# A change to a kernel

A Trainium2 kernel in raw Bass. Each change is traced through the code before it is run; then its result is given, and at the end why.

## The inputs

From the reference program:

~~~python
kernel_name = 'mk_flamingo_gated_d1_seqx_r2_539c44'
~~~

The reference program's inputs, by name, type and shape:

~~~text
x: float32 [16, 256, 2048]
ctx_4096: float32 [16, 256, 2048]
g_xattn: float32 [1]
g_ffn: float32 [1]
L0_xattn_Wq: float32 [256, 256]
L0_xattn_bq: float32 [256]
L0_xattn_Wk: float32 [256, 256]
L0_xattn_bk: float32 [256]
L0_xattn_Wv: float32 [256, 256]
L0_xattn_bv: float32 [256]
L0_xattn_Wo: float32 [256, 256]
L0_xattn_bo: float32 [256]
L0_ffn_router_weight: float32 [64, 2048]
L0_ffn_router_bias: float32 [64]
L0_ffn_expert_bias: float32 [64, 2048]
~~~

## The kernel

This version passes the check below. Parts that the changes do not touch are left out, as marked.

~~~python
from contextlib import ExitStack
import concourse.bass as bass
from concourse import mybir
F32 = mybir.dt.float32
F32R = mybir.dt.float32r
BF16 = mybir.dt.bfloat16
F16 = mybir.dt.float16
I32 = mybir.dt.int32
ALU = mybir.AluOpType
ACT = mybir.ActivationFunctionType
AX = mybir.AxisListType.X
P = 128
SUB = 32
HPG = 4
WINDOW = 16
LEFT = WINDOW // 2
KEYS = 48
CHUNK = 512
NB = CHUNK // SUB
HALF = NB // 2
UNITS = 4
EPS = 1e-5
NEG = -1e30
RSQRT_SEED = 0x5F3759DF
SCORE_SLOTS = 4
TOP = 2.0 ** 15
BLKS = NB + 1
WIN = CHUNK + SUB
def gated_window_attention_and_router(nc, x, ctx, g_xattn, g_ffn, wqT, bq, wkT, bk, wvT, bv, woT, bo,
                                      wrT, rbias, experts, out):
    B, C, T = x.shape
    G = C // P
    NCH = T // CHUNK
    N = B * NCH
    E = wrT.shape[1]
    TB = CHUNK // P
    HD = C // 8
    SCALE = float(HD) ** -0.5
    assert HD == SUB and G == 2 and NCH == 4 and HPG * HD == P and B % 2 == 0
    with ExitStack() as stack:
        def sb(name, shape, dt=F32):
            return stack.enter_context(nc.sbuf_tensor(name, shape, dt))
        def bank(name):
            return stack.enter_context(nc.psum_tensor(name, [P, 512], F32))
        def sem(name):
            return stack.enter_context(nc.semaphore(name))
# ... lines 47 to 52 left out
        c_sq = sb("c_sq", [P, G, CHUNK])
# ... lines 54 to 63 left out
        bias_o = sb("bo_col", [P, G])
# ... lines 65 to 75 left out
        x1 = [sb(f"x1_{i}", [P, G, T]) for i in range(2)]
        x1_t = sb("x1_t", [P, G, TB, P])
        wr = sb("wr", [P, T // P, E])
        ex_hi = sb("ex_hi", [2 * E, T], F32R)
        ex_lo = sb("ex_lo", [E + 2, T], F32R)
        ident = sb("ident", [P, P])
        ident_b = sb("ident_b", [P, P], BF16)
        all_ones = sb("all_ones", [P, P])
# ... lines 84 to 87 left out
        gate_a = sb("gate_a", [P, 1])
        gate_f = sb("gate_f", [P, 1])
        sq = sb("sq", [P, 2, NCH])
# ... lines 91 to 131 left out
        ps_r = bank("ps_r")
        def pair(name):
            return [sem(f"{name}{g}") for g in range(G)]
# ... lines 135 to 140 left out
        r_ld = sem("r_ld")
        sq0_ld = [sem(f"sq0_ld{i}") for i in range(NCH)]
        sq_ld = sem("sq_ld")
# ... lines 144 to 146 left out
        gate_rdy = sem("gate_rdy")
        woh_rdy = sem("woh_rdy")
        wol_rdy = sem("wol_rdy")
        sum_mm = sem("sum_mm")
        sum_rdy = sem("sum_rdy")
        sq_rdy = sem("sq_rdy")
# ... lines 153 to 162 left out
        ex_rdy = sem("ex_rdy")
# ... lines 164 to 217 left out
        def done(per, b, c, off, i):
            return b * (per * NCH) + (per * (c + off) + i + 1)
        def nth(b, c, off):
            return done(1, b, c, off, 0)
        def live(b, c, off):
            return 0 <= NCH * b + c + off < N
        def final(b, g, j):
            return (b + 1) * (NCH * G) + NCH * g + j + 1
        def finishing(b, c):
            return c >= 2 and seq(b - 1)
        def seq(b):
            return 0 <= b < B
        def need(eng, s, value):
            if value > 0:
                eng.wait_ge(s, value)
        def walk(step):
            for n in range(-2, N + NCH):
                step(n // NCH, n % NCH, (n // NCH) % 2)
        def place(c, off):
            return (c + off) % NCH, (c + off) // NCH
        def parity(c, off, par):
            return (par + (c + off) // NCH) % 2
        def cols(ch):
            return slice(ch * CHUNK, (ch + 1) * CHUNK)
        def head(h):
            return slice(SUB * h, SUB * (h + 1))
        def part(words, k):
            v = words.bitcast(F16)
            axes = " ".join(f"a{i}" for i in range(len(v.shape) - 1))
            return v.rearrange(f"{axes} (n k) -> {axes} n k", k=2)[..., k]
        OWN = slice(LEFT, LEFT + CHUNK)
        block = stack.enter_context(nc.Block())
        @block.sync
        def _(sp):
# ... lines 252 to 255 left out
            for ch in range(NCH):
                sp.dma_start(x1[0][:, :, cols(ch)],
                             ctx[0, :, cols(ch)].rearrange("(g p) t -> p g t", g=G)).then_inc(sq0_ld[ch], 16)
            sp.dma_start(wq_raw[:], wqT.rearrange("(g p) o -> p g o", g=G)).then_inc(w_ld, 16)
            sp.dma_start(att[:, :, 0:C], woT.rearrange("(g p) o -> p g o", g=G)).then_inc(w_ld, 16)
            sp.dma_start(bias_q[:], bq).then_inc(w_ld, 16)
            sp.dma_start(bias_o[:], bo).then_inc(w_ld, 16)
            sp.dma_start(gates[:, 0:1], g_xattn.partition_broadcast(P)).then_inc(w_ld, 16)
            sp.dma_start(gates[:, 1:2], g_ffn.partition_broadcast(P)).then_inc(w_ld, 16)
            sp.dma_start(c_in[:], ctx[0, :, cols(0)].rearrange("(g p) t -> p g t", g=G)).then_inc(ctx_in, 16)
            for ch in range(NCH):
                sp.dma_start(x_in[:, :, cols(ch)],
                             x[0, :, cols(ch)].rearrange("(g p) t -> p g t", g=G)).then_inc(x_ld[ch], 16)
            sp.dma_start(c_sq[:], ctx[1, :, cols(0)].rearrange("(g p) t -> p g t", g=G)).then_inc(sq_ld, 16)
            sp.dma_start(rb[:], rbias.partition_broadcast(P)).then_inc(r_ld, 16)
            sp.dma_start(wr[:], wrT.rearrange("(n p) e -> p n e", p=P)).then_inc(r_ld, 16)
            for half in range(2):
                sp.dma_start(x1[1][half * E:(half + 1) * E, 0, :], experts).then_inc(r_ld, 16)
            sp.wait_ge(sq_rdy, NCH + 1)
            sp.dma_start(c_sq[:], ctx[1, :, cols(1)].rearrange("(g p) t -> p g t", g=G)).then_inc(sq_ld, 16)
            def step(b, c, par):
                if live(b, c, 0):
                    turned, freed = nth(b, c, 0), nth(b, c, -1)
                    for g in range(G):
                        need(sp, vt_rdy[g], turned)
                        need(sp, av_mm[g], freed)
                        for h in range(HPG):
                            sp.dma_start(v_diag[head(h), g, :, head(h)],
                                         v_turn[head(h), g].rearrange("p (j d) -> p j d", d=SUB)).then_inc(vd_ld[g], 16)
                if live(b, c, 3) and live(b, c, 2):
                    ch, db = place(c, 3)
                    rows_in = ctx[b + db, :, cols(ch)].rearrange("(g p) t -> p g t", g=G)
                    need(sp, cl_rdy, nth(b, c, 2))
                    sp.dma_start(c_in[:], rows_in).then_inc(ctx_in, 16)
                if live(b, c, 8):
                    ch, db = place(c, 8)
                    rows_in = ctx[b + db, :, cols(ch)].rearrange("(g p) t -> p g t", g=G)
                    need(sp, sq_rdy, nth(b, c, 7))
                    sp.dma_start(c_sq[:], rows_in).then_inc(sq_ld, 16)
                if live(b, c, 0):
                    rows_in = x[b, :, cols(c)].rearrange("(g p) t -> p g t", g=G)
                    for g in range(G):
                        need(sp, x1_rdy[g], nth(b, c, -1))
                    sp.dma_start(x_res[:], rows_in).then_inc(res_in, 16)
                if live(b, c, 5) and live(b, c, 1):
                    ch, db = place(c, 5)
                    rows_in = x[b + db, :, cols(ch)].rearrange("(g p) t -> p g t", g=G)
                    need(sp, xl_rdy, nth(b, c, 1))
                    sp.dma_start(x_in[:, :, cols(ch)], rows_in).then_inc(x_ld[ch], 16)
                if finishing(b, c):
                    g = c - 2
                    rows_out = out[b - 1, g * P:(g + 1) * P, :]
                    need(sp, fin_rdy, final(b - 1, g, NCH - 1))
                    sp.dma_start(rows_out, x1[1 - par][:, g, :]).then_inc(out_st[g], 16)
            walk(step)
            for g in range(G):
                sp.wait_ge(out_st[g], 16 * (B + 1))
            sp.wait_ge(kv_ld, 16 * 4)
            sp.wait_ge(w_ld, 16 * 6)
            sp.wait_ge(r_ld, 16 * 4)
        @block.gpsimd
        def _(pool):
            pool.memset(ident[:], 0.0).then_inc(consts, 1)
            pool.memset(ident_b[:], 0.0).then_inc(consts, 1)
            pool.memset(mask[:], 0.0).then_inc(consts, 1)
            pool.memset(all_ones[:], 1.0).then_inc(consts, 1)
            pool.wait_ge(consts, 4)
            pool.affine_select(out=ident[:], in_=ident[:], compare_op=ALU.not_equal, fill=1.0, base=0,
# ... lines 324 to 327 left out
            for h in range(HPG):
                m = mask[head(h)]
                pool.affine_select(out=m, in_=m, compare_op=ALU.is_ge, fill=NEG, base=0,
                                   pattern=[[0, HALF], [1, KEYS]], channel_multiplier=-1).then_inc(consts, 1)
                pool.wait_ge(consts, 7 + 2 * h)
                pool.affine_select(out=m, in_=m, compare_op=ALU.is_ge, fill=NEG, base=WINDOW - 1,
                                   pattern=[[0, HALF], [-1, KEYS]], channel_multiplier=1).then_inc(consts, 1)
                pool.wait_ge(consts, 8 + 2 * h)
            pool.memset(prob[:], 0.0).then_inc(zeros, 1)
            pool.wait_ge(zeros, 2)
            pool.memset(ex_lo[E:E + 2, :].bitcast(F32), 1.0).then_inc(consts, 1)
            pool.wait_ge(consts, 15)
            def step(b, c, par):
                def halo(off):
                    ch, _ = place(c, off)
                    here = kv_win[(c + off) % 2][:].rearrange("p k g t -> p (k g) t")
                    there = kv_win[(c + off + 1) % 2][:].rearrange("p k g t -> p (k g) t")
                    if live(b, c, off + 1):
                        for g in range(G):
                            need(pool, kh_rdy[g], nth(b, c, off + 1))
                            need(pool, vl_rdy[g], nth(b, c, off + 1))
                        pool.tensor_tensor(pool_pad[:], ident[:, 0:1], ident[:, 0:1], ALU.mult)
                    if live(b, c, off) and ch < 3:
                        pool.tensor_copy(here[:, :, LEFT + CHUNK:], there[:, :, LEFT:SUB]).then_inc(halo_r, 1)
                    if live(b, c, off) and ch == 3:
                        pool.memset(here[:, :, LEFT + CHUNK:], 0.0).then_inc(halo_r, 1)
                    if live(b, c, off + 1) and ch < 3:
                        pool.tensor_copy(there[:, :, 0:LEFT], here[:, :, CHUNK:CHUNK + LEFT]).then_inc(halo_l, 1)
                    if live(b, c, off + 1) and ch == 3:
                        pool.memset(there[:, :, 0:LEFT], 0.0).then_inc(halo_l, 1)
                def attention_low(g):
                    need(pool, ah_rdy[g], nth(b, c, -1))
                    pool.tensor_tensor(att_lo[:, g], att[:, g], att_hi[:, g], ALU.subtract).then_inc(al_rdy[g], 1)
                def context_low():
                    need(pool, ch_rdy, nth(b, c, 2))
                    pool.tensor_tensor(c_lo[:], c_in[:], c_hi[:], ALU.subtract).then_inc(cl_rdy, 1)
                def x_low():
                    ch, _ = place(c, 1)
                    need(pool, xh_rdy, nth(b, c, 1))
                    pool.tensor_tensor(x_lo[:], x_in[:, :, cols(ch)], x_hi[:], ALU.subtract).then_inc(xl_rdy, 1)
                def residual(g):
                    ch, _ = place(c, -1)
                    rows = x1[parity(c, -1, par)][:, g, cols(ch)]
                    need(pool, ob_rdy[g], nth(b, c, -1))
                    need(pool, res_in, nth(b, c, -1) * 16)
                    pool.tensor_tensor(rows, rows, x_res[:, g], ALU.add).then_inc(x1_rdy[g], 1)
                def normalise(u):
                    need(pool, iv_rdy, done(UNITS, b, c, 0, u))
                    pool.tensor_tensor(score[:, u], score[:, u],
                                       p_inv[:, u, :].unsqueeze(2).to_broadcast([P, HALF, KEYS]),
                                       ALU.mult).then_inc(pm_rdy, 1)
                def low(u):
                    need(pool, ph_rdy, done(UNITS, b, c, 0, u))
                    pool.tensor_tensor(part(prob[:, u % 2], 1)[:, :, 0:KEYS], score[:, u],
                                       part(prob[:, u % 2], 0)[:, :, 0:KEYS], ALU.subtract).then_inc(pl_rdy, 1)
                def experts_split():
                    pool.wait_ge(r_ld, 16 * 4)
                    staged = x1[1][:, 0, :]
                    pool.tensor_copy(ex_hi[:], staged).then_inc(ex_rdy, 1)
                    pool.wait_ge(ex_rdy, 1)
                    pool.tensor_tensor(ex_lo[0:E], staged[0:E], ex_hi[0:E], ALU.subtract).then_inc(ex_rdy, 1)
                now, before = live(b, c, 0), live(b, c, -1)
                if live(b, c, 2):
                    context_low()
                if before:
                    attention_low(0)
                    attention_low(1)
                if now:
                    normalise(0)
                if live(b, c, 1):
                    x_low()
                if now:
                    low(0)
                    normalise(1)
                if before:
                    residual(0)
                    residual(1)
                if now:
                    normalise(2)
                    low(1)
                    normalise(3)
                    low(2)
                if live(b, c, 1) or live(b, c, 2):
                    halo(1)
                if now:
                    low(3)
                if b == -1 and c == 3:
                    experts_split()
            walk(step)
        @block.scalar
        def _(act):
            act.wait_ge(kv_ld, 16 * 4)
            act.activation(wkv_hi[:, 0], wkv_raw[:, 0], ACT.Copy).then_inc(wkh_rdy, 1)
            act.activation(x1_t[:, 0], wkv_raw[:, 1].rearrange("p g (k t) -> p (g k) t", t=P), ACT.Square,
                           accum_out=w_sq[:, 0:1]).then_inc(wsq_rdy, 1)
            act.activation(score[:, 0, 0, 0:G], bias_kv[:, 1], ACT.Square, accum_out=w_sq[:, 1:2]).then_inc(wsq_rdy, 1)
            for ch in range(NCH):
                rows = x1[0][:, :, cols(ch)]
                act.wait_ge(sq0_ld[ch], 16)
                act.activation(rows, rows, ACT.Square, accum_out=sq[:, 0, ch:ch + 1]).then_inc(sq_rdy, 1)
            def scale_weights(b, q):
                act.activation(wkv_hi[:, 1], wkv_raw[:, 1], ACT.Copy, scale=v_scale[q][:]).then_inc(wvh_rdy, 1)
            act.wait_ge(sc_step, 4)
            scale_weights(0, 0)
            act.wait_ge(zeros, 2)
            act.wait_ge(sc_rdy, 1)
            def first_queries():
                act.wait_ge(w_ld, 16 * 6)
                act.activation(gate_a[:], gates[:, 0:1], ACT.Tanh).then_inc(gate_rdy, 1)
                act.activation(gate_f[:], gates[:, 1:2], ACT.Tanh).then_inc(gate_rdy, 1)
                act.wait_ge(gate_rdy, 3)
                act.activation(wo_hi[:], att[:, :, 0:C], ACT.Copy).then_inc(woh_rdy, 1)
                act.wait_ge(ln1_rdy, 1)
                for g in range(G):
                    act.activation(wq_hi[:, g], wq_raw[:, g], ACT.Copy, scale=rs_in[:, g:g + 1]).then_inc(wqh_rdy, 1)
                act.wait_ge(sq_ld, 16)
                act.activation(c_sq[:], c_sq[:], ACT.Square, accum_out=sq[:, 1, 0:1]).then_inc(sq_rdy, 1)
            def step(b, c, par):
                def keys_high(g, off):
                    need(act, k_mm[g], nth(b, c, off))
                    need(act, s_mm, done(UNITS, b, c, off - 2, UNITS - 1))
                    need(act, halo_l, nth(b, c, off - 1))
                    act.activation(kv_win[(c + off) % 2][:, 0, g, OWN], ps_j[g][:], ACT.Identity,
                                   bias=bias_kv[:, 0, g:g + 1]).then_inc(kh_rdy[g], 1)
                def values_high(g):
                    need(act, v_mm[g], nth(b, c, 2))
                    need(act, vt_rdy[g], nth(b, c, 0))
                    need(act, halo_l, nth(b, c, 1))
                    act.activation(part(kv_win[c % 2][:, 1, g, OWN], 0), ps_j[g][:], ACT.Identity,
                                   bias=v_bias[parity(c, 2, par)][:, g:g + 1]).then_inc(vh_rdy[g], 1)
                def queries_high(g, off):
                    need(act, q_mm[g], nth(b, c, off))
                    need(act, s_mm, done(UNITS, b, c, off - 1, 2 * g + 1))
                    act.activation(q_col[:, g], ps_s[g][:], ACT.Identity,
                                   bias=bias_q[:, g:g + 1]).then_inc(qh_rdy[g], 1)
                def attention(g):
                    need(act, av_mm[g], nth(b, c, -1))
                    need(act, al_rdy[g], nth(b, c, -2))
                    act.activation(att[:, g], ps_a[g][:], ACT.Copy,
                                   scale=v_unscale[parity(c, -1, par)][:]).then_inc(ae_rdy[g], 1)
                def attention_high(g):
                    need(act, ae_rdy[g], nth(b, c, -1))
                    for i in range(G):
                        need(act, o_mm[i], nth(b, c, -2))
                    act.activation(att_hi[:, g], att[:, g], ACT.Copy).then_inc(ah_rdy[g], 1)
                def copy_rows(g, off):
                    need(act, t_mm[g], nth(b, c, off))
                    need(act, r_mm, nth(b, c, off - 1))
                    act.activation(x1_t[:, g], ps_t[:].rearrange("p (k t) -> p k t", k=TB), ACT.Copy).then_inc(xt_rdy[g], 1)
                def context_high():
                    need(act, ctx_in, nth(b, c, 2) * 16)
                    for g in range(G):
                        need(act, k_mm[g], nth(b, c, 1))
                    need(act, cl_rdy, nth(b, c, 1))
                    act.activation(c_hi[:], c_in[:], ACT.Copy).then_inc(ch_rdy, 1)
                def centre():
                    ch, db = place(c, 1)
                    need(act, x_ld[ch], (b + db + 1) * 16)
                    need(act, ln1_rdy, b + db + 1)
                    for g in range(G):
                        act.activation(x_in[:, g, cols(ch)], x_in[:, g, cols(ch)], ACT.Identity,
                                       bias=neg_mean_in[:, g:g + 1]).then_inc(xc_rdy, 1)
                def x_high():
                    ch, _ = place(c, 1)
                    need(act, xc_rdy, done(2, b, c, 1, 1))
                    for g in range(G):
                        need(act, q_mm[g], nth(b, c, 0))
                    act.activation(x_hi[:], x_in[:, :, cols(ch)], ACT.Copy).then_inc(xh_rdy, 1)
                def exponent(u):
                    need(act, sh_rdy, done(UNITS, b, c, 0, u))
                    act.activation(score[:, u], score[:, u], ACT.Exp, scale=SCALE).then_inc(e_rdy, 1)
                def high(u):
                    need(act, pm_rdy, done(UNITS, b, c, 0, u))
                    need(act, pt_rdy, done(UNITS, b, c, 0, u - 2))
                    act.activation(part(prob[:, u % 2], 0)[:, :, 0:KEYS], score[:, u], ACT.Copy).then_inc(ph_rdy, 1)
                def context_square():
                    need(act, sq_ld, nth(b, c, 7) * 16 - 64)
                    if c == 1:
                        need(act, sq_mm, b + 1)
                    at = (c + 3) % NCH
                    act.activation(c_sq[:], c_sq[:], ACT.Square,
                                   accum_out=sq[:, parity(c, 7, par), at:at + 1]).then_inc(sq_rdy, 1)
                def output_bias(g):
                    ch, _ = place(c, -1)
                    buf = x1[parity(c, -1, par)]
                    need(act, o_mm[g], nth(b, c, -1))
                    if ch == 0:
                        need(act, out_st[g], b * 16)
                    act.activation(buf[:, g, cols(ch)], ps_j[g][:], ACT.Identity,
                                   bias=bias_o[:, g:g + 1]).then_inc(ob_rdy[g], 1)
                now, before = live(b, c, 0), live(b, c, -1)
                if live(b, c, -2):
                    copy_rows(0, -2)
                if live(b, c, 7) and not (b == -1 and c == 2):
                    context_square()
                if live(b, c, 2):
                    context_high()
                if now:
                    queries_high(1, 0)
                if live(b, c, -2):
                    copy_rows(1, -2)
                if before:
                    attention(0)
                if c == 2 and seq(b + 1) and now:
                    need(act, sc_rdy, b + 2)
                    for g in range(G):
                        need(act, v_mm[g], nth(b, c, 1))
                    scale_weights(b + 1, 1 - par)
                if c == 2 and seq(b - 1):
                    need(act, wt_mm, b)
# ... lines 538 to 543 left out
                    attention_high(1)
                if now:
                    exponent(0)
                if c == 3 and seq(b + 1) and now:
                    need(act, ln1_rdy, b + 2)
                    for g in range(G):
                        need(act, q_mm[g], nth(b, c, 0))
                    for g in range(G):
                        act.activation(wq_hi[:, g], wq_raw[:, g], ACT.Copy, scale=rs_in[:, g:g + 1]).then_inc(wqh_rdy, 1)
                if live(b, c, 1):
                    centre()
                    x_high()
                if now:
                    exponent(1)
                    exponent(2)
                if before:
                    output_bias(0)
                if now:
                    high(0)
                if before:
                    output_bias(1)
                if c == 1 and seq(b - 1):
                    need(act, lg_rdy, b * G)
                    for g in range(G):
                        for j in range(2):
                            act.activation(lg[:, g, j], lg[:, g, j], ACT.Exp, bias=neg_top[:, g:g + 1],
                                           accum_out=z_all[:, g, j:j + 1]).then_inc(le_rdy, 1)
                if live(b, c, 2):
                    values_high(0)
                    values_high(1)
                if now:
                    high(1)
                    exponent(3)
                    high(2)
                if live(b, c, 2):
                    keys_high(0, 2)
                if live(b, c, 1):
                    queries_high(0, 1)
                if live(b, c, 2):
                    keys_high(1, 2)
                if now:
                    high(3)
                if b == -1 and c == 2:
                    first_queries()
                    context_square()
            walk(step)
        @block.vector
        def _(dve):
            dve.memset(v_diag[:], 0.0).then_inc(zeros, 1)
            SCALES = 5
            def scales(b, q, stage):
                base = b * SCALES
                if stage == 0:
                    need(dve, sq_mm, b + 1)
                    dve.tensor_reduce(c_sum[:], ps_t[:, 0:NCH], AX, ALU.add).then_inc(sc_step, 1)
                if stage == 1:
                    need(dve, sc_step, base + 1)
                    dve.tensor_scalar(v_root[:], c_sum[:], w_norm[:, 0:1], w_norm[:, 1:2],
                                      ALU.mult, ALU.add).then_inc(sc_step, 1)
                if stage == 2:
                    need(dve, sc_step, base + 2)
                    dve.tensor_scalar(v_root[:].bitcast(I32), v_root[:].bitcast(I32), -0.5, float(RSQRT_SEED),
                                      ALU.mult, ALU.add).then_inc(sc_step, 1)
                if stage == 3:
                    need(dve, sc_step, base + 3)
                    dve.tensor_scalar(v_scale[q][:], v_root[:], TOP, None, ALU.mult).then_inc(sc_step, 1)
                if stage == 4:
                    need(dve, sc_step, base + 4)
                    dve.reciprocal(v_unscale[q][:], v_scale[q][:]).then_inc(sc_step, 1)
                    dve.tensor_scalar(v_bias[q][:], bias_kv[:, 1], v_scale[q][:], None, ALU.mult).then_inc(sc_rdy, 1)
            def weights_low(b, q):
                need(dve, wvh_rdy, b + 1)
                dve.scalar_tensor_tensor(wkv_lo[:, 1], wkv_raw[:, 1], v_scale[q][:], wkv_hi[:, 1],
                                         ALU.mult, ALU.subtract).then_inc(wvl_rdy, 1)
            ROOT = 12
            def inverse_root(chain, base, mv, var, half, nt, rs, neg_mean, ready):
                dve.tensor_scalar(var[:], mv[:, :, 1], EPS, None, ALU.add).then_inc(chain, 1)
                dve.tensor_scalar(half[:], mv[:, :, 1], EPS, -0.5, ALU.add, ALU.mult).then_inc(chain, 1)
                dve.tensor_scalar(neg_mean[:], mv[:, :, 0], -1.0, None, ALU.mult).then_inc(chain, 1)
                dve.wait_ge(chain, base + 3)
                dve.tensor_scalar(rs[:].bitcast(I32), var[:].bitcast(I32), -0.5, float(RSQRT_SEED),
                                  ALU.mult, ALU.add).then_inc(chain, 1)
                for i in range(3):
                    dve.wait_ge(chain, base + 4 + 3 * i)
                    dve.tensor_tensor(nt[:], rs[:], rs[:], ALU.mult).then_inc(chain, 1)
                    dve.wait_ge(chain, base + 5 + 3 * i)
                    dve.tensor_tensor(nt[:], nt[:], half[:], ALU.mult).then_inc(chain, 1)
                    dve.wait_ge(chain, base + 6 + 3 * i)
                    dve.scalar_tensor_tensor(rs[:], nt[:], 1.5, rs[:], ALU.add, ALU.mult
                                             ).then_inc(chain if i < 2 else ready, 1)
            def stats_in(g, ch):
                dve.bn_stats(st_in[:, g, ch], x_in[:, g, cols(ch)]).then_inc(st1_rdy, 1)
            def aggregate_in(b):
                need(dve, st1_rdy, b * (NCH * G) + NCH * G)
                dve.memset(pad[:, 1:2], 0.0).then_inc(aggr1, 1)
                for g in range(G):
                    dve.bn_aggr(mv_in[:, g], st_in[:, g]).then_inc(aggr1, 1)
            def ln1(b):
                need(dve, aggr1, (b + 1) * (G + 1))
                inverse_root(root1, b * ROOT, mv_in, var_in, half_in, nt_in, rs_in, neg_mean_in, ln1_rdy)
            def queries_weight_low(b):
                need(dve, wqh_rdy, (b + 1) * G)
                for g in range(G):
                    dve.scalar_tensor_tensor(wq_lo[:, g], wq_raw[:, g], rs_in[:, g:g + 1], wq_hi[:, g],
                                             ALU.mult, ALU.subtract).then_inc(wql_rdy, 1)
            dve.wait_ge(wkh_rdy, 1)
            dve.tensor_tensor(wkv_lo[:, 0], wkv_raw[:, 0], wkv_hi[:, 0], ALU.subtract).then_inc(wkl_rdy, 1)
            dve.memset(pad[:, 3:4], 0.0).then_inc(fin_rdy, NCH * G)
            for g in range(G):
                dve.memset(pad[:, 4 + g:5 + g], 0.0).then_inc(out_st[g], 16)
            dve.wait_ge(wsq_mm, 1)
            dve.tensor_copy(w_norm[:], ps_t[:, NCH:NCH + 2]).then_inc(wn_rdy, 1)
            dve.wait_ge(wn_rdy, 1)
            for stage in range(SCALES):
                scales(0, 0, stage)
            weights_low(0, 0)
            dve.wait_ge(zeros, 2)
            wo_staged = att[:, :, 0:C]
            def first_statistics():
                dve.wait_ge(gate_rdy, 2)
                dve.tensor_scalar(wo_staged, wo_staged, gate_a[:], None, ALU.mult).then_inc(gate_rdy, 1)
                dve.tensor_scalar(bias_o[:], bias_o[:], gate_a[:], None, ALU.mult).then_inc(sum_rdy, 1)
                for ch in range(NCH):
                    dve.wait_ge(x_ld[ch], 16)
                    for g in range(G):
                        stats_in(g, ch)
                aggregate_in(0)
                ln1(0)
                queries_weight_low(0)
                dve.wait_ge(woh_rdy, 1)
                dve.tensor_tensor(wo_lo[:], wo_staged, wo_hi[:], ALU.subtract).then_inc(wol_rdy, 1)
                dve.wait_ge(sum_rdy, 1)
            ROUTER = 15
            def step(b, c, par):
                def values_low(g):
                    rows = kv_win[c % 2][:, 1, g, OWN]
                    need(dve, vh_rdy[g], nth(b, c, 2))
                    dve.scalar_tensor_tensor(part(rows, 1), ps_j[g][:], v_bias[parity(c, 2, par)][:, g:g + 1],
                                             part(rows, 0), ALU.add, ALU.subtract).then_inc(vl_rdy[g], 1)
                def values_turn(g):
                    need(dve, halo_r, nth(b, c, 0))
                    need(dve, vd_ld[g], nth(b, c, -1) * (16 * HPG))
                    dve.transpose(v_turn[:, g], kv_win[c % 2][:, 1, g]).then_inc(vt_rdy[g], 1)
                def scores_of(u):
                    return ps_s[u % 2][:, 0:HALF * KEYS].rearrange("p (n k) -> p n k", k=KEYS)
                def largest(u):
                    need(dve, s_mm, done(UNITS, b, c, 0, u))
                    dve.tensor_reduce(neg_max[:, u], scores_of(u), AX, ALU.max, negate=True).then_inc(mx_rdy, 1)
                def shift(u):
                    need(dve, mx_rdy, done(UNITS, b, c, 0, u))
                    need(dve, pl_rdy, done(UNITS, b, c, 0, u - SCORE_SLOTS))
                    dve.tensor_tensor(score[:, u], scores_of(u), neg_max[:, u, :].unsqueeze(2).to_broadcast([P, HALF, KEYS]),
                                      ALU.add).then_inc(sh_rdy, 1)
                def total(u):
                    need(dve, e_rdy, done(UNITS, b, c, 0, u))
                    dve.tensor_reduce(p_sum[:, u], score[:, u], AX, ALU.add).then_inc(su_rdy, 1)
                def invert(u):
                    need(dve, su_rdy, done(UNITS, b, c, 0, u))
                    dve.reciprocal(p_inv[:, u], p_sum[:, u]).then_inc(iv_rdy, 1)
                def turn(u, off):
                    need(dve, pl_rdy, done(UNITS, b, c, off, u))
                    need(dve, av_mm[u // 2], nth(b, c, off - 1))
                    dve.transpose(prob_t[:, u // 2, (u % 2) * CHUNK:(u % 2 + 1) * CHUNK],
                                  prob[:, u % 2].rearrange("p n k -> p (n k)")).then_inc(pt_rdy, 1)
                def stats_x1(g):
                    ch, _ = place(c, -1)
                    buf = x1[parity(c, -1, par)]
                    need(dve, x1_rdy[g], nth(b, c, -1))
                    dve.bn_stats(st_x1[:, g, ch], buf[:, g, cols(ch)]).then_inc(st2_rdy, 1)
                def finish(j):
                    g, buf = c - 2, x1[1 - par]
                    need(dve, mix_mm, (b - 1) * (NCH * G) + NCH * g + j + 1)
                    dve.scalar_tensor_tensor(buf[:, g, cols(j)], buf[:, g, cols(j)], row_a[:, g:g + 1],
                                             ps_a[j % 2][:], ALU.mult, ALU.add).then_inc(fin_rdy, 1)
                if b == 0 and c == 0:
                    dve.wait_ge(sum_mm, 1)
                    dve.tensor_copy(wr_sum[:], ps_r[:, 0:E]).then_inc(sum_rdy, 1)
                if b == 0 and c == 1:
                    dve.wait_ge(sum_rdy, 2)
                now, before, stats = live(b, c, 0), live(b, c, -1), live(b, c, 4) and live(b, c, 0)
                scaling = c == 1 and seq(b + 1) and now
# ... lines 725 to 830 left out
            def router_logits(b, stage):
                base = (b - 1) * ROUTER
                if stage == 0:
                    need(dve, r_mm, (b - 1) * NCH + NCH)
                    need(dve, ln2_rdy, b)
                    for g in range(G):
                        dve.scalar_tensor_tensor(wd[:, g, 0:E], wr_sum[:], neg_mean_x1[:, g:g + 1],
                                                 ps_r[:, g * E:(g + 1) * E], ALU.mult, ALU.add).then_inc(small, 1)
                if stage == 1:
                    dve.wait_ge(small, base + 2)
                    for g in range(G):
                        dve.scalar_tensor_tensor(lg[:, g, 0], wd[:, g, 0:E], rs_x1[:, g:g + 1], rb[:],
                                                 ALU.mult, ALU.add).then_inc(small, 1)
                if stage == 2:
                    dve.wait_ge(small, base + 4)
# ... lines 846 to 848 left out
                if stage == 3:
                    dve.wait_ge(small, base + 7)
                    dve.tensor_scalar(neg_top[:], top[:, :, 0], -1.0, None, ALU.mult).then_inc(small, 1)
                    dve.match_replace(lg[:, 0, 1], top[:, 0], lg[:, 0, 0], NEG).then_inc(lg_rdy, 1)
                    dve.match_replace(lg[:, 1, 1], top[:, 1], lg[:, 1, 0], NEG).then_inc(lg_rdy, 1)
            def router_weights(b, stage):
                base = (b - 1) * ROUTER
                if stage == 0:
                    need(dve, le_rdy, b * (2 * G))
                    need(dve, lg_rdy, b * G)
                    dve.reciprocal(z_inv[:], z_all[:, :, 0]).then_inc(small, 1)
                    dve.tensor_tensor(wd[:, :, 0:E], lg[:, :, 0], lg[:, :, 1], ALU.subtract).then_inc(small, 1)
                if stage == 1:
                    dve.wait_ge(small, base + 10)
                    dve.tensor_scalar(z_inv[:], z_inv[:], gate_f[:], None, ALU.mult).then_inc(small, 1)
                if stage == 2:
                    dve.wait_ge(small, base + 11)
                    dve.tensor_tensor(wd[:, :, 0:E], wd[:, :, 0:E], z_inv[:].unsqueeze(2).to_broadcast([P, G, E]),
                                      ALU.mult).then_inc(small, 1)
                if stage == 3:
                    dve.wait_ge(small, base + 12)
                    dve.tensor_reduce(w_sum[:], wd[:, :, 0:E], AX, ALU.add).then_inc(wsum_rdy, 1)
                if stage == 4:
                    need(dve, wsum_rdy, 3 * b - 2)
                    dve.tensor_tensor(w_sum[:], w_sum[:], rs_x1[:], ALU.mult).then_inc(wsum_rdy, 1)
                if stage == 5:
                    need(dve, wsum_rdy, 3 * b - 1)
                    dve.tensor_scalar(row_a[:], w_sum[:], 1.0, None, ALU.add).then_inc(wsum_rdy, 1)
                    dve.tensor_tensor(wd[:, :, E:E + 1].rearrange("p g o -> p (g o)"), w_sum[:], neg_mean_x1[:],
                                      ALU.mult).then_inc(small, 1)
                    dve.tensor_copy(wd_cat[:, :, 0:E], wd[:, :, 0:E]).then_inc(small, 1)
                if stage == 6:
                    dve.wait_ge(small, base + 14)
                    dve.tensor_tensor(wd_cat[:, :, E:2 * E], wd[:, :, 0:E], wd_cat[:, :, 0:E], ALU.subtract).then_inc(wd_rdy, 1)
                    dve.tensor_copy(wd_cat[:, :, 2 * E:3 * E + 1], wd[:]).then_inc(small, 1)
                if stage == 7:
                    dve.wait_ge(small, base + 15)
                    dve.tensor_tensor(wd_cat[:, :, 3 * E + 1:3 * E + 2], wd[:, :, E:E + 1], wd_cat[:, :, 3 * E:3 * E + 1],
                                      ALU.subtract).then_inc(wd_rdy, 1)
            walk(step)
        @block.tensor
        def _(pe):
            pe.wait_ge(consts, 15)
            pe.wait_ge(wsq_rdy, 2)
            pe.matmul(ps_t[:, NCH:NCH + 2], all_ones[:], w_sq[:, 0:2], start=True, stop=True).then_inc(wsq_mm, 1)
            pe.wait_ge(wn_rdy, 1)
            pe.wait_ge(sq_rdy, NCH)
            pe.matmul(ps_t[:, 0:NCH], all_ones[:], sq[:, 0], start=True, stop=True).then_inc(sq_mm, 1)
            pe.wait_ge(wkl_rdy, 1)
            pe.wait_ge(wvl_rdy, 1)
            def project(dst, w_hi, w_lo, g, hi, lo):
                o = slice(g * P, (g + 1) * P)
                terms = [(w_hi, hi), (w_lo, hi), (w_hi, lo)]
                n = 0
                for w, v in terms:
                    for i in range(G):
                        ins = pe.matmul(dst[:], w[:, i, o], v[:, i], start=(n == 0), stop=(n == 2 * G + 1))
                        n += 1
                return ins
            def step(b, c, par):
                def attend(g):
                    need(pe, pt_rdy, done(UNITS, b, c, -1, 2 * g + 1))
                    need(pe, vd_ld[g], nth(b, c, -1) * (16 * HPG))
                    need(pe, ae_rdy[g], nth(b, c, -2))
                    if c == 3 and seq(b - 1):
                        need(pe, fin_rdy, final(b - 1, 0, 2 + g))
                    if c == 0 and seq(b - 2):
                        need(pe, fin_rdy, final(b - 2, 1, 2 + g))
                    for j in range(BLKS):
                        skip = SUB // 2 if j else 0
                        lo = max(0, (2 * j - 1) * SUB) + skip
                        hi = min(2 * NB * SUB, (2 * j + 1) * SUB)
                        q0 = max(0, (j - 1) * SUB) + skip
                        q1 = min(CHUNK, (j + 1) * SUB)
                        for n, (kv, kp) in enumerate(((0, 0), (1, 0), (0, 1))):
                            ins = pe.matmul(ps_a[g][:, q0:q1], part(v_diag[:, g, j], kv),
                                            part(prob_t[:, g, lo:hi], kp),
                                            start=(j == 0 and n == 0), stop=(j == NB), skip_group_check=True)
                    ins.then_inc(av_mm[g], 1)
                def rows(g, off):
                    ch, _ = place(c, off)
# ... lines 930 to 936 left out
                    for k in range(TB):
                        t = ch * CHUNK + k * P
                        ins = pe.transpose(ps_t[:, k * P:(k + 1) * P], buf[:, g, t:t + P], ident[:])
                    ins.then_inc(t_mm[g], 1)
                def scores(u):
                    g, half = u // 2, u % 2
# ... lines 943 to 951 left out
                    for n in range(HALF):
                        at = (half * HALF + n) * SUB
                        for h in range(HPG):
                            ins = pe.matmul(s[head(h), n * KEYS:(n + 1) * KEYS], q_col[head(h), g, at:at + SUB],
                                            kv_win[c % 2][head(h), 0, g, at:at + KEYS],
                                            start=False, stop=(n == HALF - 1), skip_group_check=True)
                    ins.then_inc(s_mm, 1)
                def mixture(j):
                    g = c - 2
                    need(pe, wt_rdy, 2 * b)
                    if b == 1:
                        need(pe, ex_rdy, 2)
                    if j < 2 and live(b, c, -1):
                        need(pe, ae_rdy[j], nth(b, c, -1))
# ... lines 966 to 968 left out
                    else:
                        need(pe, fin_rdy, final(b - 1, g, j - 2))
                    pe.matmul(ps_a[j % 2][:], wd_both[:, g], ex_hi[:, cols(j)], start=True, stop=False)
                    pe.matmul(ps_a[j % 2][:], wd_one[:, g], ex_lo[:, cols(j)], start=False, stop=True).then_inc(mix_mm, 1)
                def output(g):
                    for i in range(G):
                        need(pe, al_rdy[i], nth(b, c, -1))
                    if b == 0 and c == 1:
                        need(pe, wol_rdy, 1)
                    if live(b, c, 1):
                        need(pe, kh_rdy[g], nth(b, c, 1))
                    project(ps_j[g], wo_hi, wo_lo, g, att_hi, att_lo).then_inc(o_mm[g], 1)
                def router():
                    ch, _ = place(c, -2)
                    need(pe, xt_rdy[1], nth(b, c, -2))
                    if ch == 0:
                        need(pe, lg_rdy, b * G)
                        if b == 0:
                            need(pe, sum_rdy, 2)
                    for k in range(TB):
                        for g in range(G):
                            ins = pe.matmul(ps_r[:, g * E:(g + 1) * E], x1_t[:, g, k], wr[:, ch * TB + k],
                                            start=(ch == 0 and k == 0 and g == 0),
                                            stop=(ch == NCH - 1 and k == TB - 1), skip_group_check=True)
                    ins.then_inc(r_mm, 1)
                def values(g):
                    need(pe, cl_rdy, nth(b, c, 2))
                    if live(b, c, -1):
                        need(pe, ob_rdy[g], nth(b, c, -1))
                    else:
                        need(pe, kh_rdy[g], nth(b, c, 1))
                    if c == 2:
                        need(pe, wvl_rdy, b + 2)
                    project(ps_j[g], wkv_hi[:, 1], wkv_lo[:, 1], g, c_hi, c_lo).then_inc(v_mm[g], 1)
                def keys(g):
                    need(pe, vl_rdy[g], nth(b, c, 2))
                    project(ps_j[g], wkv_hi[:, 0], wkv_lo[:, 0], g, c_hi, c_lo).then_inc(k_mm[g], 1)
                def queries(g, off):
                    ch, db = place(c, off)
                    need(pe, xl_rdy, nth(b, c, off))
                    if ch == 0:
                        need(pe, wql_rdy, (b + db + 1) * G)
                    need(pe, sh_rdy, done(UNITS, b, c, off - 1, 2 + g))
                    project(ps_s[g], wq_hi, wq_lo, g, x_hi, x_lo).then_inc(q_mm[g], 1)
                now, before = live(b, c, 0), live(b, c, -1)
                if before:
                    attend(0)
                if now:
                    queries(1, 0)
                if live(b, c, -2):
                    rows(1, -2)
                if now:
                    scores(0)
                if before:
                    attend(1)
                if c == 2 and seq(b - 1):
                    need(pe, wd_rdy, 2 * b)
                    need(pe, xt_rdy[1], nth(b, c, -2) if live(b, c, -2) else N)
                    for g in range(G):
                        pe.transpose(ps_t[:, g * P:(g + 1) * P], wd_cat[:, g, 0:2 * E].bitcast(F32), ident[:])
                    for g in range(G):
                        ins = pe.transpose(ps_t[0:E + 2, (G + g) * P:(G + g + 1) * P],
                                           wd_cat[:, g, 2 * E:3 * E + 2].bitcast(F32), ident[:])
                    ins.then_inc(wt_mm, 1)
                if c == 1 and seq(b + 1) and now:
                    need(pe, sq_rdy, nth(b, c, 6))
                    need(pe, xt_rdy[1], nth(b, c, -2))
                    pe.matmul(ps_t[:, 0:NCH], all_ones[:], sq[:, 1 - par], start=True, stop=True).then_inc(sq_mm, 1)
                if live(b, c, -2):
                    router()
# ... lines 1039 to 1051 left out
                if live(b, c, 2):
                    values(0)
                    values(1)
                if finishing(b, c):
                    mixture(3)
                if live(b, c, 1):
                    queries(0, 1)
                if before:
                    rows(0, -1)
                if live(b, c, 2):
                    keys(0)
                    keys(1)
                if b == -1 and c == 3:
                    pe.wait_ge(r_ld, 16 * 4)
                    for k in range(T // P):
                        ins = pe.matmul(ps_r[:, 0:E], all_ones[:], wr[:, k], start=(k == 0), stop=(k == T // P - 1))
                    ins.then_inc(sum_mm, 1)
            walk(step)
def kernel(**inputs):
    import numpy as np
    import concourse.bacc as bacc
    from concourse import mybir as _mybir
    from concourse.bass_utils import run_bass_kernel_spmd as run
    a = {k: np.asarray(v) for k, v in inputs.items()}
    col = lambda v: np.ascontiguousarray(v.reshape(2, 128).T)
    arrays = {
        "x_dram": a["x"], "ctx_dram": a["ctx_4096"], "g_xattn_dram": a["g_xattn"], "g_ffn_dram": a["g_ffn"],
        "wqT_dram": a["L0_xattn_Wq"].T, "bq_dram": col(a["L0_xattn_bq"]),
        "wkT_dram": a["L0_xattn_Wk"].T, "bk_dram": col(a["L0_xattn_bk"]),
        "wvT_dram": a["L0_xattn_Wv"].T, "bv_dram": col(a["L0_xattn_bv"]),
        "woT_dram": a["L0_xattn_Wo"].T, "bo_dram": col(a["L0_xattn_bo"]),
        "wrT_dram": a["L0_ffn_router_weight"].T, "rbias_dram": a["L0_ffn_router_bias"],
        "experts_dram": a["L0_ffn_expert_bias"],
    }
    arrays = {k: np.ascontiguousarray(v) for k, v in arrays.items()}
    nc = bacc.Bacc("TRN2", target_bir_lowering=False, num_devices=1)
    args = [nc.dram_tensor(k, v.shape, _mybir.dt.from_np(v.dtype), kind="ExternalInput").ap() for k, v in arrays.items()]
    args.append(nc.dram_tensor("out_dram", a["x"].shape, _mybir.dt.float32, kind="ExternalOutput").ap())
    gated_window_attention_and_router(nc, *args)
    r = run(nc, [arrays], core_ids=[0])
    return r.results[0]["out_dram"]
~~~

## The check

Each version is built for the chip and then run in the instruction-level simulator with its race detector on. The run must end, and the outputs must be finite and agree with the reference within bounds. A version can fail by a data race, a semaphore race, a deadlock, NaN or inf, wrong values, a read of memory that it has not written, or a refusal by the build. The simulator fills memory that was never written with NaN and refuses most reads of bytes that still belong to an earlier tile. The race detector takes semaphore waits and drains, with what follows from them, as order. Queue order serves between TensorE's matmuls and transposes, except in the row-tile case below; on another engine it does not order a compute instruction's write after an earlier compute instruction's read, whatever the distance. It also counts as data races, when nothing orders them, two engines on one PSUM bank and 32-partition quadrant, reads included; two matmuls from different row tiles of one tiling mode into one bank and quadrant; and two Pool instructions in which different Q7 cores both read or both write the same 16 partitions, the cores being counted from each operand's start partition. A wait on an engine's compute instruction covers its earlier compute instructions. Most reads of SBUF or PSUM bytes last written under another tensor's name are refused, padding included.

## Change 1, to the kernel above

~~~diff
--- before.py
+++ after.py
@@ -271,8 +271,6 @@
             sp.dma_start(wr[:], wrT.rearrange("(n p) e -> p n e", p=P)).then_inc(r_ld, 16)
             for half in range(2):
                 sp.dma_start(x1[1][half * E:(half + 1) * E, 0, :], experts).then_inc(r_ld, 16)
-            sp.wait_ge(sq_rdy, NCH + 1)
-            sp.dma_start(c_sq[:], ctx[1, :, cols(1)].rearrange("(g p) t -> p g t", g=G)).then_inc(sq_ld, 16)
             def step(b, c, par):
                 if live(b, c, 0):
                     turned, freed = nth(b, c, 0), nth(b, c, -1)
@@ -287,6 +285,9 @@
                     rows_in = ctx[b + db, :, cols(ch)].rearrange("(g p) t -> p g t", g=G)
                     need(sp, cl_rdy, nth(b, c, 2))
                     sp.dma_start(c_in[:], rows_in).then_inc(ctx_in, 16)
+                if b == -1 and c == 2:
+                    sp.wait_ge(sq_rdy, NCH + 1)
+                    sp.dma_start(c_sq[:], ctx[1, :, cols(1)].rearrange("(g p) t -> p g t", g=G)).then_inc(sq_ld, 16)
                 if live(b, c, 8):
                     ch, db = place(c, 8)
                     rows_in = ctx[b + db, :, cols(ch)].rearrange("(g p) t -> p g t", g=G)
@@ -337,6 +338,13 @@
             pool.wait_ge(zeros, 2)
             pool.memset(ex_lo[E:E + 2, :].bitcast(F32), 1.0).then_inc(consts, 1)
             pool.wait_ge(consts, 15)
+            staged = x1[1][:, 0, :]
+            def experts_high():
+                pool.wait_ge(r_ld, 16 * 4)
+                pool.tensor_copy(ex_hi[:], staged).then_inc(ex_rdy, 1)
+            def experts_low():
+                pool.wait_ge(ex_rdy, 1)
+                pool.tensor_tensor(ex_lo[0:E], staged[0:E], ex_hi[0:E], ALU.subtract).then_inc(ex_rdy, 1)
             def step(b, c, par):
                 def halo(off):
                     ch, _ = place(c, off)
@@ -380,15 +388,11 @@
                     need(pool, ph_rdy, done(UNITS, b, c, 0, u))
                     pool.tensor_tensor(part(prob[:, u % 2], 1)[:, :, 0:KEYS], score[:, u],
                                        part(prob[:, u % 2], 0)[:, :, 0:KEYS], ALU.subtract).then_inc(pl_rdy, 1)
-                def experts_split():
-                    pool.wait_ge(r_ld, 16 * 4)
-                    staged = x1[1][:, 0, :]
-                    pool.tensor_copy(ex_hi[:], staged).then_inc(ex_rdy, 1)
-                    pool.wait_ge(ex_rdy, 1)
-                    pool.tensor_tensor(ex_lo[0:E], staged[0:E], ex_hi[0:E], ALU.subtract).then_inc(ex_rdy, 1)
                 now, before = live(b, c, 0), live(b, c, -1)
                 if live(b, c, 2):
                     context_low()
+                if b == -1 and c == 3:
+                    experts_high()
                 if before:
                     attention_low(0)
                     attention_low(1)
@@ -396,6 +400,8 @@
                     normalise(0)
                 if live(b, c, 1):
                     x_low()
+                if b == -1 and c == 3:
+                    experts_low()
                 if now:
                     low(0)
                     normalise(1)
@@ -411,8 +417,6 @@
                     halo(1)
                 if now:
                     low(3)
-                if b == -1 and c == 3:
-                    experts_split()
             walk(step)
         @block.scalar
         def _(act):
@@ -431,17 +435,19 @@
             scale_weights(0, 0)
             act.wait_ge(zeros, 2)
             act.wait_ge(sc_rdy, 1)
-            def first_queries():
+            def first_gates():
                 act.wait_ge(w_ld, 16 * 6)
                 act.activation(gate_a[:], gates[:, 0:1], ACT.Tanh).then_inc(gate_rdy, 1)
                 act.activation(gate_f[:], gates[:, 1:2], ACT.Tanh).then_inc(gate_rdy, 1)
                 act.wait_ge(gate_rdy, 3)
                 act.activation(wo_hi[:], att[:, :, 0:C], ACT.Copy).then_inc(woh_rdy, 1)
+            def next_square(ch):
+                act.wait_ge(sq_ld, 16 * (ch + 1))
+                act.activation(c_sq[:], c_sq[:], ACT.Square, accum_out=sq[:, 1, ch:ch + 1]).then_inc(sq_rdy, 1)
+            def first_queries():
                 act.wait_ge(ln1_rdy, 1)
                 for g in range(G):
                     act.activation(wq_hi[:, g], wq_raw[:, g], ACT.Copy, scale=rs_in[:, g:g + 1]).then_inc(wqh_rdy, 1)
-                act.wait_ge(sq_ld, 16)
-                act.activation(c_sq[:], c_sq[:], ACT.Square, accum_out=sq[:, 1, 0:1]).then_inc(sq_rdy, 1)
             def step(b, c, par):
                 def keys_high(g, off):
                     need(act, k_mm[g], nth(b, c, off))
@@ -518,10 +524,15 @@
                 now, before = live(b, c, 0), live(b, c, -1)
                 if live(b, c, -2):
                     copy_rows(0, -2)
-                if live(b, c, 7) and not (b == -1 and c == 2):
+                if live(b, c, 7) and now:
                     context_square()
                 if live(b, c, 2):
                     context_high()
+                if b == -1 and c == 2:
+                    first_gates()
+                if b == -1 and c == 3:
+                    next_square(0)
+                    first_queries()
                 if now:
                     queries_high(1, 0)
                 if live(b, c, -2):
@@ -553,6 +564,8 @@
                 if live(b, c, 1):
                     centre()
                     x_high()
+                if b == -1 and c == 3:
+                    next_square(1)
                 if now:
                     exponent(1)
                     exponent(2)
@@ -583,9 +596,8 @@
                     keys_high(1, 2)
                 if now:
                     high(3)
-                if b == -1 and c == 2:
-                    first_queries()
-                    context_square()
+                if b == -1 and c == 3:
+                    next_square(2)
             walk(step)
         @block.vector
         def _(dve):
@@ -659,10 +671,10 @@
             weights_low(0, 0)
             dve.wait_ge(zeros, 2)
             wo_staged = att[:, :, 0:C]
+            dve.wait_ge(gate_rdy, 2)
+            dve.tensor_scalar(wo_staged, wo_staged, gate_a[:], None, ALU.mult).then_inc(gate_rdy, 1)
+            dve.tensor_scalar(bias_o[:], bias_o[:], gate_a[:], None, ALU.mult).then_inc(sum_rdy, 1)
             def first_statistics():
-                dve.wait_ge(gate_rdy, 2)
-                dve.tensor_scalar(wo_staged, wo_staged, gate_a[:], None, ALU.mult).then_inc(gate_rdy, 1)
-                dve.tensor_scalar(bias_o[:], bias_o[:], gate_a[:], None, ALU.mult).then_inc(sum_rdy, 1)
                 for ch in range(NCH):
                     dve.wait_ge(x_ld[ch], 16)
                     for g in range(G):
@@ -1011,6 +1023,11 @@
                     need(pe, sh_rdy, done(UNITS, b, c, off - 1, 2 + g))
                     project(ps_s[g], wq_hi, wq_lo, g, x_hi, x_lo).then_inc(q_mm[g], 1)
                 now, before = live(b, c, 0), live(b, c, -1)
+                if b == -1 and c == 3:
+                    pe.wait_ge(r_ld, 16 * 4)
+                    for k in range(T // P):
+                        ins = pe.matmul(ps_r[:, 0:E], all_ones[:], wr[:, k], start=(k == 0), stop=(k == T // P - 1))
+                    ins.then_inc(sum_mm, 1)
                 if before:
                     attend(0)
                 if now:
@@ -1061,11 +1078,6 @@
                 if live(b, c, 2):
                     keys(0)
                     keys(1)
-                if b == -1 and c == 3:
-                    pe.wait_ge(r_ld, 16 * 4)
-                    for k in range(T // P):
-                        ins = pe.matmul(ps_r[:, 0:E], all_ones[:], wr[:, k], start=(k == 0), stop=(k == T // P - 1))
-                    ins.then_inc(sum_mm, 1)
             walk(step)
 def kernel(**inputs):
     import numpy as np
~~~

### Trace

1. Hunks in order.
- SP: the wait `sq_rdy >= NCH + 1` and the second `c_sq` load (`sq_ld`) move from the preamble into step (-1,2), after the `c_in` load.
- Pool: `experts_split` becomes `experts_high` (after `context_low`) and `experts_low` (after `x_low`), both in step (-1,3); touches `x1[1]`, `ex_hi`, `ex_lo`, `ex_rdy`, `r_ld`.
- Act: `first_queries` splits into `first_gates` (step (-1,2), after `context_high`) and a shorter `first_queries` (step (-1,3)); `next_square(0..2)` replaces the early squares; `context_square` now needs `now`.
- DVE: the wait `gate_rdy >= 2` and two gate multiplies move into the preamble.
- PE: the `ps_r` sum over `wr` moves from the end of step (-1,3) to its start.

2. Squares: are counts and columns unchanged? Formerly column 0 came from `first_queries`. At (-1,2) index -4+2+7 = 5, column (2+3)%4 = 1, half (1 + 9//4)%2 = 1, wait 6*16-64 = 32. At (-1,3) column 2, half (1+10//4)%2 = 1, wait 48. `next_square(ch)` waits 16, 32, 48 and writes `sq[:, 1, 0..2]`: identical. At (0,0) `now` holds, the wait is 8*16-64 = 64, the column is 3 and the half is (0+7//4)%2 = 1. `sq_rdy` is 4 from the preamble, then 5, 6, 7, 8. PE at (0,1) needs nth(0,1,6) = 8. For later steps, `live(b,c,7)` already implies `now` once b >= 0, so `and now` removes only the two early steps. Counts agree.

3. Does SP now block itself? Step (-1,2) on SP: `live` 0 is false; index 1 and index 0 live, so it waits `cl_rdy >= 1` (Pool's context_low for chunk 0) and issues the second `c_in` load. It then waits `sq_rdy >= 5`, loads column chunk 1; then index 6, waits `sq_rdy >= 6`, loads chunk 2. Step (-1,3): waits `cl_rdy >= 2`, loads `c_in`; waits `sq_rdy >= 7`, loads chunk 3, making `sq_ld` 64; then `xl_rdy >= 1`.
Act reaches square 5 in (-1,3) after `context_high`, which needs `ctx_in >= 32`. That load is issued ahead of the `sq_rdy >= 5` wait, so the circle that the old position would have made does not exist.

4. Square 6 follows `centre` and `x_high`. `centre` needs `x_ld[0] >= 16` (preamble load) and `ln1_rdy >= 1`; `x_high` needs `q_mm >= 0`, no wait. Neither depends on the SP loads still queued. Square 7 closes the Act step and needs `sq_ld >= 48`, whose load needs only square 6. The `c_in` load for chunk 2 is wanted by Act only in step (0,0). No circle on this path.

5. Each `c_sq` load waits for the previous square's `sq_rdy`, and each square waits for its load's full count. Act's in-place write is therefore ordered against both neighbours; the three loads cannot be in flight together, so their `sq_ld` counts do not mix. This matches the Trainium skill's DMA page, "DMA: Bandwidth & Descriptors", that a full completion count means that the data has landed.

6. Is DVE's earlier gate wait a circle? DVE waits `gate_rdy >= 2` before any step. Act gives those two after its preamble and `context_high` for chunk 0, which needs `ctx_in >= 16`, `k_mm` 0 and `cl_rdy` 0. Act's preamble waits `sc_step >= 4`, `zeros >= 2`, `sc_rdy >= 1`, all produced by DVE (with PE and Pool preambles) above the new lines. `weights_low(0, 0)` needs `wvh_rdy` from Act's preamble. `first_gates` then waits `gate_rdy >= 3`, whose third increment is DVE's multiply of `wo_staged`, right after its wait for 2. The wait closes.

7. Data for those multiplies: Act waits `w_ld >= 96` before the first tanh, so `gate_rdy >= 2` carries the landed `att` staging, `bias_o` and gates to DVE. `wo_hi` reads after the third increment; `wo_lo` still waits `woh_rdy >= 1`. `bias_o` is read by `output_bias` after `o_mm`, whose first `output` waits `wol_rdy`, a DVE instruction later than the multiply. `att` is overwritten by `attention` only after `av_mm`, behind DVE transposes that follow `first_statistics`. Ordered.

8. Could DVE reach `first_statistics` before the work Act now needs first? The call lies in left-out lines. Yet the printed passing code bounds it: old Act ran `keys_high` for chunk 0 before `first_queries`, and those need `k_mm >= 1`, then `vl_rdy >= 1`, so `values_low` for chunk 0 precedes the `wqh_rdy` wait on DVE. Old Act also needed `ln1_rdy` before any of step (-1,3), so the statistics precede chunk 1's `values_low`. New Act needs, before `first_queries`, only `context_high` for chunk 1: `k_mm >= 1`, `cl_rdy >= 1`, `ctx_in >= 32`. All follow from step (-1,2) work. The call's position thus stays compatible.

9. PE's sum at the start of (-1,3): `r_ld >= 64` comes from four preamble loads issued before SP's walk. `all_ones` is covered by `consts >= 15`. `ps_r` is read by DVE after `sum_mm >= 1` and next written by `router`, which waits `sum_rdy >= 2`; the first `start=True` write clears its bits. The rest of PE's step waits for nothing that waits for the old position. No hazard found.

10. Pool in (-1,3): `context_low`, `experts_high` (`r_ld >= 64`), `x_low` (`xh_rdy >= 1`), `experts_low`, `halo(1)`. `ex_lo[0:E]` reads `ex_hi` after `ex_rdy >= 1`. All operands start at partition 0, so cores match; the memset at `ex_lo[E:E + 2]` was waited for by `consts >= 15`. `staged` in `x1[1]` is next written by `output_bias` at b = 1, behind `o_mm` and thus later Pool `al_rdy` increments. `mixture` still waits `ex_rdy >= 2`. Act's `x_high` needs nothing from `experts_high`. Closed.

11. Forecast: no reachable fault stands. The riskiest new access is the moved `c_sq` reload with its SP wait for `sq_rdy >= 5`; the earlier `c_in` load, gated only by `cl_rdy >= 1`, closes its deadlock suspicion, and the successive `sq_rdy` waits close its race. The remaining risk is in DVE's left-out step lines. The expected outcome is a pass.

Verdict before the run: it passes the check (chance of passing: 89 in 100).

### Result

The version passed the check. It also gave the right result on a Trainium2 chip.

## Why change 1 passed

A near version deadlocked:

~~~text
DeadlockException: Deadlock detected!
simulate(): machine quiescent with 12 timeline(s) still parked — deadlock:
  Core 0: ACT waits for SP, SP waits for ACT.
  Core 0: ACT is stuck at I-3922 (EventSemaphore, just before kernel.py:487): ctx_in (Sem100) is 16 and must be >= 32. SP I-79 (DMACopy, kernel.py:289) would add 16, but comes 1 instruction after I-77, where SP is stuck; 62 more instructions would add to it.
  Core 0: SP is stuck at I-77 (DMACopy, kernel.py:275): sq_rdy (Sem125) is 4 and must be >= 5. ACT I-3926 (Activation, kernel.py:445) would add 1, but comes 3 instructions after I-3922, where ACT is stuck; 59 more instructions would add to it.
[cut]
~~~

From that version to this one:

~~~diff
--- before.py
+++ after.py
@@ -272,6 +272,4 @@
             for half in range(2):
                 sp.dma_start(x1[1][half * E:(half + 1) * E, 0, :], experts).then_inc(r_ld, 16)
-            sp.wait_ge(sq_rdy, NCH + 1)
-            sp.dma_start(c_sq[:], ctx[1, :, cols(1)].rearrange("(g p) t -> p g t", g=G)).then_inc(sq_ld, 16)
             def step(b, c, par):
                 if live(b, c, 0):
@@ -288,4 +286,7 @@
                     need(sp, cl_rdy, nth(b, c, 2))
                     sp.dma_start(c_in[:], rows_in).then_inc(ctx_in, 16)
+                if b == -1 and c == 2:
+                    sp.wait_ge(sq_rdy, NCH + 1)
+                    sp.dma_start(c_sq[:], ctx[1, :, cols(1)].rearrange("(g p) t -> p g t", g=G)).then_inc(sq_ld, 16)
                 if live(b, c, 8):
                     ch, db = place(c, 8)
~~~

The easiest place to break was SP's queue. Act now takes the fifth square, `next_square(0)`, in step (-1,3), after `context_high`, which waits `ctx_in >= 32`. The second `c_in` load supplies that count. In this version SP issues it in step (-1,2), gated only by `cl_rdy >= 1`, and waits `sp.wait_ge(sq_rdy, NCH + 1)` afterwards. That order keeps it right.

The near version differs in those lines alone. There the same wait and the chunk 1 `c_sq` load stood before the walk, so SP stopped with `sq_rdy` at 4 of 5. The message names the circle: Act's I-3922 lacks `ctx_in` (16 of 32), SP's I-79 would add 16 but comes after SP's stuck I-77, and Act's I-3926, which would raise `sq_rdy`, comes after I-3922.

The first kernel had the early wait too. It was protected because `first_queries` took that square at the end of step (-1,2), where Act had needed only `ctx_in >= 16`.

The rule comes from code and message: instructions queued behind an unmet wait do not issue, so a wait must not stand ahead of what its own producer needs. The run on a chip also gave the right result.

The trace in hindsight. The forecast was right. Step 3 decided it: it found the circle that the old SP position would make and the `c_in` load ahead of the wait that removes it. Its values recount correctly: `cl_rdy` 1 and 2, `sq_rdy` 5, 6 and 7, `sq_ld` 64.

Step 4 is false in one detail: "`x_high` needs `q_mm >= 0`, no wait". `x_high` also waits `xc_rdy >= 2`, which `centre` raises just before on Act, so the conclusion stands. Step 8's "only" is also too strong: `next_square(0)` stands between that `context_high` and `first_queries` and waits `sq_ld >= 16`. Its load is in SP's preamble, so that conclusion stands as well.

Step 8 inferred the left-out call position of `first_statistics` from the order of the passing code; step 7 leans on it for `att`. The pass settles the doubt in step 11 about the left-out DVE lines, as far as these runs reach.

To carry over. When a producer's work moves later in one engine's program, check every queue that waits for it: the wait must come after any load on that queue which the producer now needs first.
